# Moving the output-step matmuls behind the first expert tiles, hoisting set-up work on the vector engine, and loading the output row indices one chunk ahead

A Trainium2 kernel in raw Bass, reviewed for correctness before it was run.

## The reference

~~~python
import numpy as np
import jax
import jax.numpy as jnp
def _softmax(x, axis=-1):
    return jax.nn.softmax(x, axis=axis)
def _gelu(x):
    return jax.nn.gelu(x, approximate=True)
def _silu(x):
    return jax.nn.silu(x)
def _sigmoid(x):
    return jax.nn.sigmoid(x)
def _layernorm(x, axis=-1, eps=1e-05):
    m = jnp.mean(x, axis=axis, keepdims=True)
    v = jnp.var(x, axis=axis, keepdims=True)
    return (x - m) / jnp.sqrt(v + eps)
def _scatter_add(tgt, idx, src, axis=0):
    return tgt.at[idx].add(src)
def _segment_sum(src, seg, n):
    return jax.ops.segment_sum(src, seg, n)
kernel_name = 'mk_lm_tower_d1_tok_ids768_r4_bb73b2'
def setup_inputs(seed: int=0):
    np.random.seed(seed)
    _w = jnp.asarray
    def _rec_inputs():
        import jax
        import jax.numpy as jnp
        _rk = jax.random.key(seed)
        x = jax.random.randint(jax.random.fold_in(_rk, 1), (64, 128), 0, 12564, jnp.int32)
        return x
    x = _rec_inputs()
    def _L0_tok_setup():
        import jax, jax.numpy as jnp
        import numpy as np
        B, T, V, C = (8, 512, 50257, 192)
        def _rosa(x):
            Bx, Tx = x.shape
            eq = (x[:, :, None] == x[:, None, :]).astype(jnp.int32)
            def step(prev, eq_row):
                cur = (jnp.pad(prev[:, :-1], ((0, 0), (1, 0))) + 1) * eq_row
                return (cur, cur)
            init = jnp.zeros((Bx, Tx), jnp.int32)
            _, rows = jax.lax.scan(step, init, jnp.swapaxes(eq, 0, 1)[1:])
            L = jnp.swapaxes(jnp.concatenate([init[None], rows], axis=0), 0, 1)
            mask = jnp.tril(jnp.ones((Tx, Tx), dtype=bool), -1)
            j = jnp.arange(Tx, dtype=jnp.float32)
            TIE = 1e-05
            scored = jnp.where(mask[None], L.astype(jnp.float32) + j[None, None, :] * TIE, -1.0)
            best_j = jnp.argmax(scored, axis=2)
            pred_idx = jnp.minimum(best_j + 1, Tx - 1)
            preds = jnp.take_along_axis(x, pred_idx, axis=1)
            no_match = jnp.max(jnp.where(mask[None], L, 0), axis=2) == 0
            return jnp.where(no_match, -1, preds)
        key = jax.random.key(seed)
        k1, k2 = jax.random.split(key)
        idx = jax.random.randint(k1, (B, T), 0, V)
        emb = jax.random.normal(k2, (V, C), dtype=jnp.float32)
        return {'idx': idx, 'emb': emb}
    _L0_tok_all = _L0_tok_setup()
    _L0_tok_in = {k: v for k, v in _L0_tok_all.items() if k in ('emb',)}
    del _L0_tok_all
    def _L0_attn_setup():
        import jax, jax.numpy as jnp
        import numpy as np
        HIDDEN = 192
        HEADS = 8
        key = jax.random.key(seed)
        ks = jax.random.split(key, 5)
        b, n = (2, 256)
        x = jax.random.normal(ks[0], (b, n, HIDDEN), dtype=jnp.float32)
        W_qkv = jax.random.normal(ks[1], (HIDDEN, 3 * HIDDEN * HEADS), dtype=jnp.float32) * 0.02
        b_qkv = jnp.zeros((3 * HIDDEN * HEADS,), dtype=jnp.float32)
        W_proj = jax.random.normal(ks[2], (HEADS * HIDDEN, HIDDEN), dtype=jnp.float32) * 0.02
        b_proj = jnp.zeros((HIDDEN,), dtype=jnp.float32)
        return {'x': x, 'W_qkv': W_qkv, 'b_qkv': b_qkv, 'W_proj': W_proj, 'b_proj': b_proj}
    _L0_attn_all = _L0_attn_setup()
    _L0_attn_in = {k: v for k, v in _L0_attn_all.items() if k in ('W_qkv', 'b_qkv', 'W_proj', 'b_proj')}
    del _L0_attn_all
    def _L0_ffn_setup():
        import jax, jax.numpy as jnp
        import numpy as np
        CAPACITY_FACTOR = 1.25
        key = jax.random.key(seed)
        ks = jax.random.split(key, 5)
        B, S, D, F, E = (8, 512, 192, 768, 8)
        return {'x': jax.random.normal(ks[0], (B, S, D), jnp.float32), 'switch_w': jax.random.normal(ks[1], (D, E), jnp.float32) * 0.02, 'switch_b': jnp.zeros((E,), jnp.float32), 'w1': jax.random.normal(ks[2], (E, D, F), jnp.float32) * 0.02, 'b1': jnp.zeros((E, F), jnp.float32), 'w2': jax.random.normal(ks[3], (E, F, D), jnp.float32) * 0.02, 'b2': jnp.zeros((E, D), jnp.float32)}
    _L0_ffn_all = _L0_ffn_setup()
    _L0_ffn_in = {k: v for k, v in _L0_ffn_all.items() if k in ('switch_w', 'switch_b', 'w1', 'b1', 'w2', 'b2')}
    del _L0_ffn_all
    return {'x': x, 'L0_tok_emb': _L0_tok_in['emb'], 'L0_attn_W_qkv': _L0_attn_in['W_qkv'], 'L0_attn_b_qkv': _L0_attn_in['b_qkv'], 'L0_attn_W_proj': _L0_attn_in['W_proj'], 'L0_attn_b_proj': _L0_attn_in['b_proj'], 'L0_ffn_switch_w': _L0_ffn_in['switch_w'], 'L0_ffn_switch_b': _L0_ffn_in['switch_b'], 'L0_ffn_w1': _L0_ffn_in['w1'], 'L0_ffn_b1': _L0_ffn_in['b1'], 'L0_ffn_w2': _L0_ffn_in['w2'], 'L0_ffn_b2': _L0_ffn_in['b2']}
def reference(x, L0_tok_emb, L0_attn_W_qkv, L0_attn_b_qkv, L0_attn_W_proj, L0_attn_b_proj, L0_ffn_switch_w, L0_ffn_switch_b, L0_ffn_w1, L0_ffn_b1, L0_ffn_w2, L0_ffn_b2):
    import jax
    import jax.numpy as jnp
    def _L0_tok_ref(idx, emb):
        import jax, jax.numpy as jnp
        import numpy as np
        B, T, V, C = (8, 512, 50257, 192)
        def _rosa(x):
            Bx, Tx = x.shape
            eq = (x[:, :, None] == x[:, None, :]).astype(jnp.int32)
            def step(prev, eq_row):
                cur = (jnp.pad(prev[:, :-1], ((0, 0), (1, 0))) + 1) * eq_row
                return (cur, cur)
            init = jnp.zeros((Bx, Tx), jnp.int32)
            _, rows = jax.lax.scan(step, init, jnp.swapaxes(eq, 0, 1)[1:])
            L = jnp.swapaxes(jnp.concatenate([init[None], rows], axis=0), 0, 1)
            mask = jnp.tril(jnp.ones((Tx, Tx), dtype=bool), -1)
            j = jnp.arange(Tx, dtype=jnp.float32)
            TIE = 1e-05
            scored = jnp.where(mask[None], L.astype(jnp.float32) + j[None, None, :] * TIE, -1.0)
            best_j = jnp.argmax(scored, axis=2)
            pred_idx = jnp.minimum(best_j + 1, Tx - 1)
            preds = jnp.take_along_axis(x, pred_idx, axis=1)
            no_match = jnp.max(jnp.where(mask[None], L, 0), axis=2) == 0
            return jnp.where(no_match, -1, preds)
        p = _rosa(idx)
        out = emb[jnp.clip(p, 0)]
        return jnp.where((p == -1)[..., None], 0.0, out)
    def _L0_attn_ref(x, W_qkv, b_qkv, W_proj, b_proj):
        import jax, jax.numpy as jnp
        import numpy as np
        HIDDEN = 192
        HEADS = 8
        b, n, c = x.shape
        qkv = x @ W_qkv + b_qkv
        q, k, v = jnp.split(qkv, 3, axis=-1)
        q = q.reshape(b, HEADS, n, HIDDEN)
        k = k.reshape(b, HEADS, n, HIDDEN)
        v = v.reshape(b, HEADS, n, HIDDEN)
        energy = jnp.einsum('bhqd,bhkd->bhqk', q, k)
        scaling = jnp.float32(HIDDEN ** 0.5)
        attn = jax.nn.softmax(energy, axis=-1) / scaling
        out = jnp.einsum('bhal,bhlv->bhav', attn, v)
        out = out.reshape(b, n, HEADS * HIDDEN)
        return out @ W_proj + b_proj
    def _L0_ffn_ref(x, switch_w, switch_b, w1, b1, w2, b2):
        import jax, jax.numpy as jnp
        import numpy as np
        CAPACITY_FACTOR = 1.25
        B, S, D = x.shape
        E = w1.shape[0]
        xf = x.reshape(-1, D)
        N = xf.shape[0]
        capacity = int(CAPACITY_FACTOR * N / E)
        probs = jax.nn.softmax(xf @ switch_w + switch_b, axis=-1)
        prob_max = jnp.max(probs, axis=-1)
        routes = jnp.argmax(probs, axis=-1)
        sort_idx = jnp.lexsort((-prob_max, routes))
        counts = jnp.bincount(routes, length=E)
        starts = jnp.concatenate([jnp.zeros((1,), counts.dtype), jnp.cumsum(counts)[:-1]])
        rank_sorted = jnp.arange(N) - starts[routes[sort_idx]]
        rank = jnp.zeros((N,), jnp.int32).at[sort_idx].set(rank_sorted.astype(jnp.int32))
        keep = rank < capacity
        dest_e = jnp.where(keep, routes, E)
        dest_c = jnp.where(keep, rank, 0)
        buf = jnp.zeros((E + 1, capacity, D), xf.dtype).at[dest_e, dest_c].set(xf)
        h = jax.nn.gelu(jnp.einsum('ecd,edf->ecf', buf[:E], w1) + b1[:, None, :], approximate=False)
        o = jnp.einsum('ecf,efd->ecd', h, w2) + b2[:, None, :]
        y_exp = o[routes, dest_c]
        y = jnp.where(keep[:, None], y_exp, xf)
        out = y * prob_max[:, None]
        return out.reshape(B, S, D)
    h = _L0_tok_ref(x, L0_tok_emb)
    h = h + _L0_attn_ref(_layernorm(h, axis=-1), L0_attn_W_qkv, L0_attn_b_qkv, L0_attn_W_proj, L0_attn_b_proj)
    h = h + _L0_ffn_ref(_layernorm(h, axis=-1), L0_ffn_switch_w, L0_ffn_switch_b, L0_ffn_w1, L0_ffn_b1, L0_ffn_w2, L0_ffn_b2)
    return h
_drawn_inputs = setup_inputs
def setup_inputs(seed=0):
    import zlib
    import numpy as np
    out = dict(_drawn_inputs(seed))
    spreads = {'L0_attn_b_qkv': (0.0, 0.1),
     'L0_attn_b_proj': (0.0, 0.1),
     'L0_ffn_switch_b': (0.0, 0.1),
     'L0_ffn_b1': (0.0, 0.8),
     'L0_ffn_b2': (0.0, 0.276)}
    factors = {}
    for name, (base, spread) in spreads.items():
        noise = np.random.default_rng([zlib.crc32(name.encode()), seed]).standard_normal(out[name].shape)
        drawn = base * np.exp(spread * noise) if base else spread * noise
        out[name] = jnp.asarray(drawn.astype(out[name].dtype))
    for name, factor in factors.items():
        out[name] = (out[name] * factor).astype(out[name].dtype)
    return out
~~~

## The kernel before

This version passed the check below.

Parts that the change does not touch are left out, as marked.

~~~python
from contextlib import ExitStack
import concourse.bass as bass
from concourse import mybir
ALU = mybir.AluOpType
ACT = mybir.ActivationFunctionType
AX = mybir.AxisListType
F32 = mybir.dt.float32
BF16 = mybir.dt.bfloat16
I32 = mybir.dt.int32
P = 128
B, T = 64, 128
N = B * T
D = 192
HEADS = 8
HD = HEADS * D
DH = D // 2
GT = T // HEADS
G = N // GT
GC = G // P
CG = P // GT
UNIT = 4
CU = P // UNIT
BU = GT // UNIT
CHUNKS = (G + 1 + CG - 1) // CG
OC = BU * CHUNKS
COLS = 80
E = 8
F = 768
FC = F // P
CAP = int(1.25 * N / E)
TILES = (CHUNKS * P + E * (P - 1)) // P
FOUR = 4
PAIR = 2
PROBES = 28
SPLIT = (2, 3, 4, 5)
LEAST = SPLIT[-1] + 1
ROW = D + 4
FILLS = 8
FILLED = 4
EPS = 1e-5
NOWHERE = 65536.0
VOCAB_PAD = -1.0
assert TILES + FOUR <= COLS and CHUNKS + 1 + FOUR <= COLS
def build(nc, x, emb, w_qkv, b_qkv, w_proj, b_proj, sw, sb_, w1, b1, w2, b2, out):
    ctx = ExitStack()
    with ctx:
        def sb(name, shape, dt=F32):
            return ctx.enter_context(nc.sbuf_tensor(name, shape, dt))
        def sem(name):
            return ctx.enter_context(nc.semaphore(name))
        pred_d = nc.dram_tensor("pred_d", (N,), F32, kind="Internal").ap()
        prob_d = nc.dram_tensor("prob_d", (CHUNKS * CU, 2 * GT), F32, kind="Internal").ap()
        xh_d = nc.dram_tensor("xh_d", ((CHUNKS + FOUR) * P, 2 * D), F32, kind="Internal").ap()
        xs_d = nc.dram_tensor("xs_d", ((TILES + E + FOUR) * P, ROW), F32, kind="Internal").ap()
        o_d = nc.dram_tensor("o_d", ((CHUNKS + 1) * P, D), F32, kind="Internal").ap()
        v_d = nc.dram_tensor("v_d", (P, HD), F32, kind="Internal").ap()
# ... lines 57 to 66 left out
        WORK = 11264
# ... lines 68 to 72 left out
        iota_f = sb("iota_f", [P, P])
        iota_q = sb("iota_q", [P, CG, GT])
        iota_g = sb("iota_g", [P, GC])
        iota_z = sb("iota_z", [P, GT])
        iota_u = sb("iota_u", [P, CU, UNIT])
        iota_k = sb("iota_k", [P, GT])
        iota_k1 = sb("iota_k1", [P, GT])
        iota_o = sb("iota_o", [P, OC])
        iota_b = sb("iota_b", [UNIT, CHUNKS * CG])
        tok_of = sb("tok_of", [P, GC, GT])
        place_of = sb("place_of", [P, COLS])
        units = sb("units", [UNIT, HEADS, GT], BF16)
        others = sb("others", [UNIT, HEADS, GT], BF16)
        pred_base = sb("pred_base", [B, T])
        minus_half = sb("minus_half", [P, 1])
        match_j = sb("match_j", [P, B])
        pred_i = sb("pred_i", [P, COLS], I32)
        match_f = sb("match_f", [P, COLS])
        mult_c = sb("mult_c", [P, COLS])
        valid = sb("valid", [P, COLS])
        prob_c = sb("prob_c", [P, COLS])
        route_c = sb("route_c", [P, COLS])
        not_big = sb("not_big", [UNIT, CHUNKS * CG])
        out_tok = sb("out_tok", [P, OC], I32)
        out_place = sb("out_place", [P, OC + BU])
        out_keep = sb("out_keep", [P, OC + BU])
        slot_f = sb("slot_f", [P, COLS])
        slot_i = sb("slot_i", [P, COLS], I32)
        place_v = sb("place_v", [P, COLS])
        zero = sb("zero", [P, 2 * D])
        ones_b = sb("ones_b", [P, P], BF16)
        idx_4 = sb("idx_4", [P, BU], I32)
        idx_2 = idx_4[:, 0:PAIR]
        zroute = sb("zroute", [P, 1])
        left_f = sb("left_f", [P, 1])
        place_1 = sb("place_1", [P, 1])
        expert_i = sb("expert_i", [1, COLS], I32)
        zlist = sb("zlist", [P, 1])
        counts_i = sb("counts_i", [1, 3], I32)
        pick_c = sb("pick_c", [P, GC, COLS])
        classes = sb("classes", [P, 2, GC])
        act = sb("act", [P, GC])
        place_k = sb("place_k", [P, GC, GT])
        unit_i = sb("unit_i", [P, GC], I32)
        idx_a = sb("idx_a", [P, 1], I32)
        tid = sb("tid", [P, 1], I32)
        emb_t = sb("emb_t", [P, D])
        h_next = sb("h_next", [P, D])
# ... lines 121 to 129 left out
        rt = sb("rt", [P, 64])
        sm = sb("sm", [P, 4, CG])
        rk = sb("rk", [P, 24, GC])
        rki = sb("rki", [P, 6, GC], I32)
# ... lines 134 to 137 left out
        banks = [ctx.enter_context(nc.psum_tensor(f"bank{i}", [P, 512], F32)) for i in range(8)]
# ... lines 139 to 146 left out
        RB = 8
        NB = B // RB
# ... lines 149 to 151 left out
        XW = 2 * T + 2
        TR = GC * GT
# ... lines 154 to 369 left out
        def _(sp):
# ... lines 371 to 419 left out
            with sp.Fori(0, n, PAIR) as c:
                sp.wait_ge(s_sx_free, c + 1)
                sp.sem_inc(s_sp_steps, 1)
                sp.dma_start(sx[:, :, 0:D], xh_d[bass.ds(c * P, PAIR * P), 0:D].rearrange("(a p) d -> p a d", p=P)).then_inc(s_sx_in, 16)
            sp.wait_ge(s_slots_known, 1)
            m = sp.value_load(counts_i[0:1, 1:2], min_val=1, max_val=TILES)
            sp.wait_ge(s_xs_done, 1)
# ... lines 427 to 446 left out
        def _(pool):
# ... lines 448 to 535 left out
            for t in range(GC):
                pool.indirect_dma_start(full[:, t, :, :].rearrange("p w r -> p (w r)"), None, prob_d,
                                        bass.IndirectOffsetOnAxis(ap=unit_i[:, t:t + 1], axis=0)).then_inc(s_full_in, 16)
            pool.wait_ge(s_slots_known, 1)
            pool.wait_ge(s_xs_clear, n * 16 + 16 * (E + FOUR))
            pool.sem_inc(s_pool_steps, 1)
# ... lines 542 to 555 left out
            pool.sem_inc(s_pool_steps, 1)
            m = pool.value_load(counts_i[0:1, 1:2], min_val=1, max_val=TILES)
            with pool.Fori(0, m + 1) as t:
                pool.wait_ge(s_ob_ready, t + 1)
                pool.sem_inc(s_pool_steps, 1)
                pool.tensor_copy(place_1[:, :], pl[:, bass.ds(t, 1)])
                pool.drain()
                pool.tensor_scalar(idx_a[:, :], place_1[:, :], -1.0, NOWHERE, ALU.mult, ALU.add)
                pool.drain()
                pool.indirect_dma_start(o_d, bass.IndirectOffsetOnAxis(ap=idx_a[:, 0:1], axis=0), ob, None,
                                        bounds_check=CHUNKS * P - 1, oob_is_err=False).then_inc(s_o_out, 16)
                pool.wait_ge(s_o_out, t * 16 + 16)
                pool.sem_inc(s_ob_stored, 1)
            pool.sem_inc(s_o_done, 1)
            pool.wait_ge(s_fill_out, 16 * FILLS)
            pool.wait_ge(s_zt_ready, 1)
            pool.indirect_dma_start(out_groups, bass.IndirectOffsetOnAxis(ap=zs_i[:, 0:1], axis=0),
                                    zt[:, :, :].rearrange("p r d -> p (r d)"), None,
                                    bounds_check=G - 1, oob_is_err=False).then_inc(s_z_out, 16)
            with pool.Fori(0, n) as c:
                pool.tensor_copy(idx_4[:, :], out_tok[:, bass.ds(c * BU, BU)])
                pool.drain()
                for i in range(BU):
                    pool.wait_ge(s_y_ready, c * BU + i + 1)
                    pool.sem_inc(s_pool_steps, 1)
                    pool.indirect_dma_start(out_rows, bass.IndirectOffsetOnAxis(ap=idx_4[:, i:i + 1], axis=0), yo[:, i, :], None,
                                            bounds_check=N - 1, oob_is_err=False).then_inc(s_y_out, 16)
                pool.wait_ge(s_y_out, c * 64 + 64)
                pool.sem_inc(s_yo_free, 1)
            pool.wait_ge(s_z_out, 16)
            pool.nop()
        @block.scalar
        def _(se):
            se.dma_start(bproj_s[:, :], b_proj.rearrange("(o n) -> o n", o=1)).then_inc(s_small_in, 16)
            se.dma_start(wsw_s[0:DH, :, :], sw.rearrange("(h p) e -> p h e", h=2)).then_inc(s_small_in, 16)
            se.dma_start(wsw_s[DH:DH + 1, 0, :], sb_.rearrange("(o n) -> o n", o=1)).then_inc(s_small_in, 16)
            se.dma_start(wproj_s[:, :, :], w_proj.rearrange("(j p) d -> p j d", p=DH)).then_inc(s_wproj_in, 16)
            se.dma_start(w1_s[0:DH, 0, :, :], w1[:, 0:DH, :].rearrange("e p f -> p e f")).then_inc(s_w1_in, 16)
            se.dma_start(w1_s[0:DH, 1, :, :], w1[:, DH:D, :].rearrange("e p f -> p e f")).then_inc(s_w1_in, 16)
            se.dma_start(w1_s[DH:DH + 1, 0, :, :], b1.rearrange("(o e) f -> o e f", o=1)).then_inc(s_w1_in, 16)
            se.sem_inc(s_act_tiles, 9)
            se.wait_ge(s_counts, 1)
            n = se.value_load(counts_i[0:1, 0:1], min_val=1, max_val=CHUNKS)
            with se.Fori(0, n) as c:
                se.wait_ge(s_v_moved, c * 128 + 128)
# ... lines 601 to 604 left out
                for i in range(4):
                    k = 3 + 2 * i
                    se.wait_ge(s_tile_mm, c * 15 + k + 1)
                    se.copy(qt[:, i % 2, :, 4 * (i // 2):4 * (i // 2) + 4, :].rearrange("p g j r -> p j g r"),
                            mm[k % 4][0:DH, :].rearrange("p (j g r) -> p j g r", j=4, g=CG)).then_inc(s_act_tiles, 1)
                for half in range(2):
                    se.wait_ge(s_max_ready, c * 2 + half + 1)
                    for g in range(4 * half, 4 * half + 4):
                        last = se.activation(ex[:, g, :], ps_s[half][:, P * (g % 4):P * (g % 4 + 1)], ACT.Exp, bias=sm[:, 1, g:g + 1])
                    last.then_inc(s_exp_ready, 1)
                se.wait_ge(s_lmax_ready, c + 1)
                se.activation(rt[:, 8:16], ps_l, ACT.Exp, bias=rt[:, 1:2], accum_out=rt[:, 2:3]).then_inc(s_lexp_ready, 1)
                for half in range(2):
                    se.wait_ge(s_pt_mm, c * 2 + half + 1)
                    se.copy(pt[:, 4 * half:4 * half + 4, :].rearrange("p g a -> p (g a)"), ps_t[:, :]).then_inc(s_pt_ready, 1)
                for i in range(2):
                    k = 11 + 2 * i
# ... lines 622 to 625 left out
            se.activation(rt[:, 8:16], ps_l, ACT.Exp, bias=rt[:, 1:2], accum_out=rt[:, 2:3]).then_inc(s_lexp_ready, 1)
            se.wait_ge(s_slots_known, 1)
            m = se.value_load(counts_i[0:1, 1:2], min_val=1, max_val=TILES)
            def take_rows(t):
                se.wait_ge(s_gxt_mm, t + 1)
                se.copy(gxt[0:DH, :, :], ps_s[0][0:DH, 0:2 * P].rearrange("p (h t) -> p h t", h=2)).then_inc(s_gxt_ready, 1)
                se.copy(pl[:, bass.ds(t + 1, 1)], gx[:, D:D + 1]).then_inc(s_pl_ready, 1)
            def expert_row(t):
                se.wait_ge(s_o_mm, t + 1)
                se.wait_ge(s_ob_stored, t + 1)
                se.copy(ob, ps_y).then_inc(s_ob_ready, 1)
            se.wait_ge(s_gx_in, 16)
            se.wait_ge(s_ones_set, 1)
            take_rows(0)
            def experts_tile(t):
# ... lines 641 to 645 left out
                for i in range(2):
                    se.wait_ge(s_ht_mm, t * 2 + i + 1)
                    se.copy(ht[:, 3 * i:3 * i + 3, :].rearrange("p c t -> p (c t)"), mm[2 + i][:, 0:384]).then_inc(s_ht_act, 1)
            se.wait_ge(s_bz_ready, 1)
            with se.Fori(0, FILLED) as t:
# ... lines 651 to 659 left out
        def _(pe):
# ... lines 661 to 669 left out
            for t in range(GC):
                last = pe.matmul(mm[0][:, 3 * COLS:3 * COLS + 1], pick_z[:, t, :], ones[:, 0:1], start=t == 0, stop=t == GC - 1)
            last.then_inc(s_picks_mm, 1)
            pe.wait_ge(s_wqkv_in, 48)
            pe.wait_ge(s_wproj_in, 16)
# ... lines 675 to 683 left out
            LEFT = {k: k - 4 for k in range(4, 15)}
# ... lines 685 to 699 left out
            with pe.Fori(0, n) as c:
# ... lines 701 to 706 left out
                for i in range(8):
# ... lines 708 to 710 left out
                    for j in range(4):
# ... lines 712 to 714 left out
                        last = pe.matmul(o_, wqkv_s[0:DH, 1, a:a + DH], xt[0:DH, 1, :], start=False, stop=True)
                    last.then_inc(s_tile_mm, 1)
                pe.wait_ge(s_mdiag, c + 1)
                pe.wait_ge(s_pt_ready, c * 2 + 1)
                pe.matmul(ps_t[:, 0:P], ones[:, :], mdiag[:, :], start=True, stop=True).then_inc(s_mrow_mm, 1)
                pe.wait_ge(s_act_tiles, c * 9 + 16)
                pe.wait_ge(s_dve_tiles, c * 6 + 10)
                pe.wait_ge(s_sides, c + 1)
                for half in range(2):
                    for g in range(4 * half, 4 * half + 4):
# ... lines 725 to 728 left out
                        last = pe.matmul(o_, sides[:, g, :, :].rearrange("p j k -> p (j k)"),
                                         others[:, :, :].rearrange("p j k -> p (j k)"), start=False, stop=True)
                    last.then_inc(s_s_mm, 1)
                pe.wait_ge(s_xn_ready, c + 2)
                turn_rows(xn, ps_x, ps_x2).then_inc(s_xt_mm, 1)
# ... lines 734 to 736 left out
                for half in range(2):
                    pe.wait_ge(s_p_ready, c * 2 + half + 1)
                    pe.wait_ge(s_pt_ready, c * 2 + half + 1)
                    for g in range(4 * half, 4 * half + 4):
                        last = pe.transpose(ps_t[:, P * (g % 4):P * (g % 4 + 1)], ex[:, g, :], ident[:, :])
                    last.then_inc(s_pt_mm, 1)
                pe.wait_ge(s_v_moved, c * 128 + 256)
                for i in range(4):
# ... lines 745 to 748 left out
                    for g in range(4 * gq, 4 * gq + 4):
                        last = pe.matmul(mm[k % 4][0:DH, P * (g % 4):P * (g % 4 + 1)],
                                         vp[:, g, half * DH:(half + 1) * DH], pt[:, g, :], start=True, stop=True)
                    last.then_inc(s_tile_mm, 1)
                pe.wait_ge(s_act_tiles, c * 9 + 18)
                pe.wait_ge(s_dve_tiles, c * 6 + 12)
                pe.matmul(ps_y, ones[0:1, :], bproj_s[0:1, :], start=True, stop=False)
                for j in range(HEADS):
                    for half in range(2):
                        last = pe.matmul(ps_y, ot[:, half, j, :], wproj_s[:, 2 * j + half, :],
                                         start=False, stop=j == HEADS - 1 and half == 1)
                last.then_inc(s_y_mm, 1)
            router(n)
            pe.wait_ge(s_probT_ready, 1)
            pe.matmul(mm[0][:, 0:1], first[:, :], prob_c[:, 1:2], start=True, stop=True)
            pe.matmul(mm[0][:, 1:2], first[:, :], route_c[:, 1:2], start=True, stop=True).then_inc(s_p0_mm, 1)
            pe.transpose(mm[1][0:CHUNKS, 0:P], prob_c[:, 1:CHUNKS + 1], ident[:, :])
            pe.transpose(mm[1][0:CHUNKS, P:2 * P], route_c[:, 1:CHUNKS + 1], ident[:, :]).then_inc(s_probT_mm, 1)
            pe.wait_ge(s_eqc_ready, 1)
            half_e = E // 2
            for i in range(2):
                rows = eqc[:, half_e * i:half_e * (i + 1), :].rearrange("p e c -> p (e c)")
                pe.matmul(ps_s[i][:, 0:half_e * CHUNKS], before[:, :], rows, start=True, stop=True)
                last = pe.matmul(mm[2 + i][:, 0:half_e * CHUNKS], ones[:, :], rows, start=True, stop=True)
            last.then_inc(s_eqc_mm, 1)
            def probe(k):
                pe.wait_ge(s_hit_ready, k + 1)
                for i in range(8):
                    last = pe.matmul(ps_s[1][:, 0:E * 8], ones_b[:, :], hit[:, :, 8 * i:8 * i + 8], start=i == 0, stop=i == 7)
                last.then_inc(s_hit_mm, 1)
            pe.wait_ge(s_steps_ready, 1)
            for i, lhs in enumerate((pick_k, pick_s2)):
                for t in range(GC):
                    last = pe.matmul(mm[i][:, 0:OC], lhs[:, t, :], pick_o[:, t, :], start=t == 0, stop=t == GC - 1)
            last.then_inc(s_steps_mm, 1)
            pe.wait_ge(s_w1_in, 48)
            pe.wait_ge(s_w2_in, 16 * FC)
            pe.wait_ge(s_b2_in, 16)
            m = pe.value_load(counts_i[0:1, 1:2], min_val=1, max_val=TILES)
            def expert_out(t, e):
                pe.wait_ge(s_ob_stored, t + 1)
                pe.wait_ge(s_ht_act, t * 2 + 2)
                pe.matmul(ps_y, ones[0:1, :], b2_s[0:1, bass.ds(e, 1), :].rearrange("p e d -> p (e d)"), start=True, stop=False)
                for f in range(FC):
                    last = pe.matmul(ps_y, ht[:, f, :], w2_s[:, f, bass.ds(e, 1), :].rearrange("p e d -> p (e d)"), start=False, stop=f == FC - 1)
                last.then_inc(s_o_mm, 1)
            def experts_tile(t):
                e_before = pe.value_load(expert_i[0:1, bass.ds(t, 1)], min_val=0, max_val=E - 1)
                e = pe.value_load(expert_i[0:1, bass.ds(t + 1, 1)], min_val=0, max_val=E - 1)
                pe.wait_ge(s_gxt_ready, t + 1)
                for i in range(2):
                    fs = slice(384 * i, 384 * (i + 1))
                    pe.matmul(mm[i][:, 0:384], gxt[:, 0, :], w1_s[:, 0, bass.ds(e, 1), fs].rearrange("p e f -> p (e f)"), start=True, stop=False)
                    pe.matmul(mm[i][:, 0:384], gxt[0:DH, 1, :], w1_s[0:DH, 1, bass.ds(e, 1), fs].rearrange("p e f -> p (e f)"), start=False, stop=True).then_inc(s_h_mm, 1)
                expert_out(t, e_before)
                pe.wait_ge(s_gx_in, t * 16 + 32)
                turn_rows(gx, ps_s[0][:, 0:P], ps_s[0][:, P:2 * P]).then_inc(s_gxt_mm, 1)
                for i in range(2):
                    pe.wait_ge(s_hs_ready, t * 2 + i + 1)
                    for f in range(3):
                        last = pe.transpose(mm[2 + i][:, P * f:P * (f + 1)], hs[:, 384 * i + P * f:384 * i + P * (f + 1)], ident[:, :])
                    last.then_inc(s_ht_mm, 1)
            pe.wait_ge(s_steps_read, 1)
            pe.wait_ge(s_gx_in, 16)
            turn_rows(gx, ps_s[0][:, 0:P], ps_s[0][:, P:2 * P]).then_inc(s_gxt_mm, 1)
            with pe.Fori(0, SPLIT[0]) as t:
                experts_tile(t)
            probe(0)
            with pe.Fori(SPLIT[0], SPLIT[1]) as t:
                experts_tile(t)
            pe.wait_ge(s_above_ready, 1)
            pe.matmul(ps_t[:, 320:320 + E], ones[:, :], red, start=True, stop=True).then_inc(s_above_mm, 1)
            pe.wait_ge(s_left_known, 1)
            left = pe.value_load(counts_i[0:1, 2:3], min_val=1, max_val=PROBES)
            with pe.Fori(0, left) as k:
                probe(k + 1)
            with pe.Fori(SPLIT[1], SPLIT[2]) as t:
                experts_tile(t)
            pe.wait_ge(s_tie_ready, 1)
            pe.matmul(ps_t[:, 0:E], ones[:, :], red, start=True, stop=True)
            flat = trow[:, :, :].rearrange("p e t -> p (e t)")
            pe.matmul(ps_t[:, 64:64 + E * GC], before[:, :], flat, start=True, stop=True)
            pe.matmul(ps_t[:, 128:128 + E * GC], ones[:, :], flat, start=True, stop=True).then_inc(s_tie_mm, 1)
            with pe.Fori(SPLIT[2], SPLIT[3]) as t:
                experts_tile(t)
            pe.wait_ge(s_keep_ready, 1)
            pe.matmul(ps_t[:, 256:257], ones[:, :], keep_z[:, TR:TR + 1], start=True, stop=True)
            for t in range(GC):
                last = pe.matmul(ps_s[1][:, 0:OC], pick_k[:, t, :], pick_o[:, t, :], start=t == 0, stop=t == GC - 1)
            last.then_inc(s_keep_mm, 1)
            with pe.Fori(SPLIT[3], m) as t:
                experts_tile(t)
            e_last = pe.value_load(expert_i[0:1, bass.ds(m, 1)], min_val=0, max_val=E - 1)
            expert_out(m, e_last)
            def turn_selection(c):
                pe.wait_ge(s_selt_ready, c + 1)
                for i in range(BU):
                    last = pe.transpose(ps_t[:, P * i:P * (i + 1)], sel_t[:, i, :], ident[:, :])
                last.then_inc(s_sel_mm, 1)
            turn_selection(0)
            with pe.Fori(0, n) as c:
# ... lines 850 to 856 left out
        def _(dve):
# ... lines 858 to 891 left out
            def rows_of(a):
                return a.rearrange("p t r -> p (t r)")
            def over(a, dims):
                return a.to_broadcast([P] + dims)
            dve.memset(reset_g[:, :, :], 1.0)
# ... lines 897 to 955 left out
            dve.drain()
            def in_chunk(dst, values):
                def cells(a, n_):
                    return a[:, :, :].rearrange("p t (n k) -> p t n k", n=n_)
# ... lines 960 to 982 left out
            n = dve.value_load(counts_i[0:1, 0:1], min_val=1, max_val=CHUNKS)
            def norm(dst, src, s, count):
                then(dve.bn_stats(s[:, 0:6], src))
                dve.bn_aggr(s[:, 6:8], s[:, 0:6]).then_inc(s_var_ready, 1)
                dve.wait_ge(s_dev_ready, count)
                return dve.tensor_scalar(dst, src, s[:, 6:7], s[:, 8:9], ALU.subtract, ALU.mult)
            def turned(dst, src=ps_m[:, D:D + 2 * P]):
                return dve.tensor_copy(dst[0:DH, :, :], src[0:DH, :].rearrange("p (h t) -> p h t", h=2))
            def embed(c, count):
# ... lines 992 to 1010 left out
            with dve.Fori(0, n) as c:
# ... lines 1012 to 1014 left out
                for i in range(4):
                    k = 4 + 2 * i
                    dve.wait_ge(s_tile_mm, c * 15 + k + 1)
                    dve.tensor_copy(kt[:, i % 2, :, 4 * (i // 2):4 * (i // 2) + 4, :].rearrange("p g j r -> p j g r"),
                                    mm[k % 4][0:DH, :].rearrange("p (j g r) -> p j g r", j=4, g=CG)).then_inc(s_dve_tiles, 1)
                    if i == 1:
                        embed(c + 1, c * 2 + 2)
                dve.wait_ge(s_mrow_mm, c + 1)
                dve.tensor_copy(mrow[:, :], ps_t[:, 0:P]).then_inc(s_mrow_ready, 1)
                for half in range(2):
                    gs = slice(4 * half, 4 * half + 4)
                    dve.wait_ge(s_s_mm, c * 2 + half + 2)
                    then(dve.tensor_reduce(sm[:, 0, gs], ps_s[half][:, :].rearrange("p (g l) -> p g l", g=4), AX.X, ALU.max))
                    dve.tensor_scalar(sm[:, 1, gs], sm[:, 0, gs], -1.0, None, ALU.mult).then_inc(s_max_ready, 1)
                dve.wait_ge(s_xt_mm, c + 2)
                turned(xt).then_inc(s_xt_ready, 1)
                for half in range(2):
                    gs = slice(4 * half, 4 * half + 4)
                    dve.wait_ge(s_exp_ready, c * 2 + half + 1)
                    then(dve.tensor_tensor(ex[:, gs, :].rearrange("p g (j k) -> p g j k", j=HEADS), ex[:, gs, :].rearrange("p g (j k) -> p g j k", j=HEADS),
                                           over(mrow[:, GT * 4 * half:GT * 4 * (half + 1)].rearrange("p (g o k) -> p g o k", g=4, o=1), [4, HEADS, GT]), ALU.mult))
                    then(dve.tensor_reduce(sm[:, 2, gs], ex[:, gs, :], AX.X, ALU.add))
                    then(dve.tensor_scalar(sm[:, 3, gs], sm[:, 2, gs], 1e-30, float(D) ** 0.5, ALU.max, ALU.mult))
                    then(dve.reciprocal(sm[:, 3, gs], sm[:, 3, gs]))
                    if half == 0:
# ... lines 1040 to 1042 left out
                                      ALU.mult).then_inc(s_p_ready, 1)
                route_tail(c)
                for i in range(2):
                    k = 12 + 2 * i
                    dve.wait_ge(s_tile_mm, c * 15 + k + 1)
                    dve.tensor_copy(ot[:, 1, :, 64 * i:64 * i + 64].rearrange("p j (g r) -> p g j r", r=GT),
                                    mm[k % 4][0:DH, :].rearrange("p (g j r) -> p g j r", g=4, j=HEADS)).then_inc(s_dve_tiles, 1)
                dve.wait_ge(s_y_mm, c + 2)
                dve.wait_ge(s_xf_out, c * 16 + 16)
                then(dve.tensor_tensor(h1, h_cur[:, :], ps_y, ALU.add))
                norm(xf, h1, st2, c * 2 + 3).then_inc(s_xf_ready, 1)
            dve.wait_ge(s_xft_mm, n + 1)
            turned(xft).then_inc(s_xft_ready, 1)
            route_tail(n)
            dve.drain().then_inc(s_probT_ready, 1)
            dve.wait_ge(s_probT_mm, 1)
            dve.memset(pT[:, :, :], 0.0)
            dve.drain()
            then(dve.tensor_copy(pT[:, :, 0:P], mm[1][0:CHUNKS, 0:2 * P].rearrange("p (w m) -> p w m", w=2)))
            for i in range(2):
                windows = bass.AP(area, pT_at + (P + GT) * i, [[2 * 3 * HD, CHUNKS], [UNIT, CU], [1, GT]])
                dve.tensor_copy(pTx[:, :, i, :], windows)
            dve.drain().then_inc(s_probT_ready, 1)
            def by_t(a):
                return a.rearrange("p (t r) -> p t r", t=GC)
            def by_group(dst, values):
                return dve.tensor_tensor(dst[:, :, :].rearrange("p t (q r) -> p t q r", q=CG), pick_u[:, :, :].rearrange("p t (q r) -> p t q r", q=CG),
                                         over(values.rearrange("p t (o r) -> p t o r", o=1), [GC, CG, GT]), ALU.mult)
            rc = route_c[:, 1:CHUNKS + 1]
            for e in range(E):
                dve.scalar_tensor_tensor(out=eqc[:, e, :], in0=rc, scalar=float(e), in1=valid[:, 0:CHUNKS], op0=ALU.is_equal, op1=ALU.mult)
            dve.memset(reset_c[:, :, :], 1.0)
            dve.memset(reset_r[:, :, :], 1.0)
            dve.drain().then_inc(s_eqc_ready, 1)
            dve.memset(reset_c[:, :, 0:1], 0.0)
            dve.memset(reset_r[:, :, 0:1], 0.0)
            dve.wait_ge(s_p0_mm, 1)
            dve.wait_ge(s_zrow_in, 16)
            dve.tensor_copy(zroute[:, :], mm[0][:, 1:2])
            then(dve.tensor_copy(p0, mm[0][:, 0:1]))
            dve.scalar_tensor_tensor(out=bz, in0=xh0[:, 0:D], scalar=p0, in1=xh0[:, D:2 * D], op0=ALU.mult, op1=ALU.add).then_inc(s_bz_ready, 1)
            dve.wait_ge(s_eqc_mm, 1)
            he = E // 2
            for i in range(2):
                dve.tensor_copy(csum[:, he * i:he * (i + 1), :].rearrange("p e c -> p (e c)"), mm[2 + i][:, 0:he * CHUNKS])
            dve.drain()
            then(dve.tensor_tensor_scan(cinc[:, :, :].rearrange("p e c -> p (e c)"), reset_c[:, :, :].rearrange("p e c -> p (e c)"),
                                        csum[:, :, :].rearrange("p e c -> p (e c)"), 0.0, ALU.mult, ALU.add))
            tot = cinc[:, :, CHUNKS - 1]
            dve.tensor_scalar(tl_i[:, 0, :], tot, float(P - 1), None, ALU.add)
            then(dve.tensor_tensor(posn[:, :, :], cinc[:, :, :], csum[:, :, :], ALU.subtract))
            then(dve.tensor_scalar(tl_i[:, 0, :], tl_i[:, 0, :], 7, None, ALU.arith_shift_right))
            then(dve.tensor_copy(tl[:, 0, :], tl_i[:, 0, :]))
            then(dve.tensor_tensor_scan(tl[:, 1, :], ones[:, 0:E], tl[:, 0, :], 0.0, ALU.mult, ALU.add))
            dve.tensor_scalar(counts_i[0:1, 1:2], tl[0:1, 1, E - 1:E], float(LEAST), None, ALU.max)
            then(dve.tensor_tensor(tl[:, 2, :], tl[:, 1, :], tl[:, 0, :], ALU.subtract))
            then(dve.tensor_scalar(tl[:, 3, :], tl[:, 2, :], float(P), None, ALU.mult))
            then(dve.tensor_tensor(tcmp[:, :, :], tl[0:1, 2, :].rearrange("p (o e) -> p o e", o=1).to_broadcast([1, TILES, E]),
                                   iota_f[0:1, 0:TILES].rearrange("p (t o) -> p t o", o=1).to_broadcast([1, TILES, E]), ALU.is_le))
# ... lines 1102 to 1104 left out
            for i in range(2):
                es = slice(he * i, he * (i + 1))
                dve.tensor_tensor(posn[:, es, :], posn[:, es, :], ps_s[i][:, 0:he * CHUNKS].rearrange("p (e c) -> p e c", e=he), ALU.add)
            dve.drain()
            then(dve.tensor_tensor(posn[:, :, :], posn[:, :, :], eqc[:, :, :], ALU.mult))
            dve.memset(slot_f[:, :], 0.0)
            dve.drain()
            then(dve.tensor_reduce(slot_f[:, 0:CHUNKS], posn[:, :, :].rearrange("p e c -> p c e"), AX.X, ALU.add))
            then(dve.tensor_copy(slot_i[:, :], slot_f[:, :]))
            dve.tensor_tensor(slot_i[:, :], slot_f[:, :], place_v[:, :], ALU.add)
            dve.drain()
            dve.sem_inc(s_slots_known, 1)
            then(dve.scalar_tensor_tensor(out=by_t(slot_v), in0=over(rk[:, 16, :].rearrange("p (t o) -> p t o", o=1), [GC, GT]), scalar=float(UNIT),
                                          in1=place_k[:, :, :], op0=ALU.mult, op1=ALU.add))
            for t in range(GC):
                dve.tensor_scalar(pick_u[:, t, :], flat_q, rk[:, 19, t:t + 1], None, ALU.is_equal)
                dve.tensor_scalar(pick_o[:, t, :], iota_o[:, :], rk[:, 20, t:t + 1], None, ALU.is_equal)
            dve.drain()
            by_group(pick_k, tok_of[:, :, :])
            by_group(pick_s2, by_t(slot_v))
            dve.drain().then_inc(s_steps_ready, 1)
            dve.wait_ge(s_steps_mm, 1)
            dve.tensor_scalar(out_tok[:, :], mm[0][:, 0:OC], -1.0, NOWHERE, ALU.mult, ALU.add)
            dve.memset(out_place[:, OC:OC + BU], 0.0)
            dve.memset(out_keep[:, OC:OC + BU], 0.0)
            dve.tensor_copy(out_place[:, 0:OC], mm[1][:, 0:OC]).then_inc(s_steps_read, 1)
            dve.memset(gxt[DH:DH + 1, 0, :], 1.0)
            dve.memset(ht[:, :, :], 0.0)
            dve.memset(pl[:, :], 0.0)
            dve.drain().then_inc(s_ones_set, 1)
            dve.sem_inc(s_ht_act, 2)
            dve.wait_ge(s_full_in, 16 * GC)
            then(dve.tensor_tensor(at_place, over(place_k[:, :, :].rearrange("p t (r o) -> p (t r) o", o=1), [TR, GT]),
                                   over(k_row, [TR, GT]), ALU.is_equal))
            fp = keep_z[:, 0:TR]
            fr = keep
            for i, dst in enumerate((fp, fr)):
                then(dve.tensor_tensor(at_work.rearrange("p (t r) k -> p t r k", t=GC), at_place.rearrange("p (t r) k -> p t r k", t=GC),
                                       over(full[:, :, i, :].rearrange("p t (o k) -> p t o k", o=1), [GC, GT, GT]), ALU.mult))
                then(dve.tensor_reduce(dst, at_work, AX.X, ALU.add))
            for e in range(E):
                dve.tensor_scalar(member[:, e, :], fr, float(e), None, ALU.is_equal)
                dve.scalar_tensor_tensor(out=score[:, e, :], in0=fr, scalar=float(e), in1=fp, op0=ALU.is_equal, op1=ALU.mult)
            dve.memset(thr, 0.0)
            dve.memset(step, 1.0)
            dve.drain()
            def per_expert(a):
                return a.rearrange("p (e o) -> p e o", o=1).to_broadcast([P, E, TR])
            def mark(count_from):
                return dve.tensor_tensor(hit[:, :, :], score[:, :, :], per_expert(count_from), ALU.is_ge).then_inc(s_hit_ready, 1)
            def take(count):
                dve.wait_ge(s_hit_mm, count)
                then(dve.tensor_reduce(red, ps_s[1][:, 0:E * 8].rearrange("p (e n) -> p e n", e=E), AX.X, ALU.add))
                then(dve.scalar_tensor_tensor(out=cand, in0=red, scalar=float(CAP), in1=cand, op0=ALU.is_ge, op1=ALU.mult))
                then(dve.tensor_tensor(thr, thr, cand, ALU.max))
            then(dve.tensor_scalar(cand, iota_f[:, 0:E], zroute[:, :], None, ALU.is_equal))
            then(dve.tensor_scalar(cand, cand, p0, None, ALU.mult))
            then(dve.tensor_scalar(rem, cand, 0.0, 2.0, ALU.is_equal, ALU.mult))
            then(dve.tensor_tensor(cand, cand, rem, ALU.add))
            mark(cand)
# ... lines 1165 to 1168 left out
            dve.wait_ge(s_above_mm, 1)
            then(dve.tensor_scalar(rem, ps_t[:, 320:320 + E], float(CAP), None, ALU.is_gt))
            then(dve.tensor_reduce(left_f[:, :], rem, AX.X, ALU.max))
            dve.tensor_scalar(rem[:, 0:1], left_f[:, :], float(PROBES - 1), 1.0, ALU.mult, ALU.add)
# ... lines 1173 to 1219 left out
            def select(c, count):
                dve.tensor_copy(step_cols[:, 0, :], out_place[:, bass.ds(c * BU, BU)])
                then(dve.tensor_copy(step_cols[:, 1, :], out_keep[:, bass.ds(c * BU, BU)]))
                for i in range(BU):
                    last = dve.tensor_scalar(sel_t[:, i, :], iota_f[:, :], step_cols[:, 0, i:i + 1], None, ALU.is_equal)
                last.then_inc(s_selt_ready, 1)
                dve.wait_ge(s_sel_mm, count)
                dve.tensor_copy(sel[:, :, :].rearrange("p s m -> p (s m)"), ps_t[:, :]).then_inc(s_sel_ready, 1)
            def both_rows(c, count):
                dve.wait_ge(s_cx_in, count)
# ... lines 1230 to 1241 left out
            with dve.Fori(0, n) as c:
                dve.wait_ge(s_yo_free, c + 1)
                for i in range(BU):
                    dve.wait_ge(s_row_mm, c * BU + i + 1)
                    then(dve.tensor_copy(yo[:, i, :], mm[i][:, 0:D]))
                    dve.scalar_tensor_tensor(out=yo[:, i, :], in0=mm[i][:, D:2 * D], scalar=step_cols[:, 1, i:i + 1], in1=yo[:, i, :],
# ... lines 1248 to 1252 left out
_INS = ["x", "L0_tok_emb", "L0_attn_W_qkv", "L0_attn_b_qkv", "L0_attn_W_proj", "L0_attn_b_proj",
        "L0_ffn_switch_w", "L0_ffn_switch_b", "L0_ffn_w1", "L0_ffn_b1", "L0_ffn_w2", "L0_ffn_b2"]
def kernel(**inputs):
# ... lines 1256 to 1260 left out
    for name in _INS:
        a = _np.ascontiguousarray(inputs[name])
        arrays[f"in_{name}"] = a
        args.append(nc.dram_tensor(f"in_{name}", a.shape, mybir.dt.from_np(a.dtype), kind="ExternalInput").ap())
    args.append(nc.dram_tensor("out_0", (B, T, D), F32, kind="ExternalOutput").ap())
# ... lines 1266 to 1269 left out
~~~

## The change

The change shortens the stretch between routing and the first expert tile. The vector engine publishes the expert-membership table before it builds the probability windows, and it clears the expert buffers earlier. The tensor engine starts expert tiles as soon as the slots are known and runs the output-step matmuls after two tiles, in `ps_t` and `ps_s[1]` instead of `mm[0]` and `mm[1]`. The pool engine fetches each chunk's row indices before that chunk's rows are ready, with four spare columns in `out_tok` for the last fetch.

~~~diff
--- before.py
+++ after.py
@@ -92,9 +92,9 @@
         valid = sb("valid", [P, COLS])
         prob_c = sb("prob_c", [P, COLS])
         route_c = sb("route_c", [P, COLS])
         not_big = sb("not_big", [UNIT, CHUNKS * CG])
-        out_tok = sb("out_tok", [P, OC], I32)
+        out_tok = sb("out_tok", [P, OC + BU], I32)
         out_place = sb("out_place", [P, OC + BU])
         out_keep = sb("out_keep", [P, OC + BU])
         slot_f = sb("slot_f", [P, COLS])
         slot_i = sb("slot_i", [P, COLS], I32)
@@ -567,22 +567,24 @@
                 pool.wait_ge(s_o_out, t * 16 + 16)
                 pool.sem_inc(s_ob_stored, 1)
             pool.sem_inc(s_o_done, 1)
             pool.wait_ge(s_fill_out, 16 * FILLS)
+            pool.tensor_copy(idx_4[:, :], out_tok[:, 0:BU])
+            pool.drain()
             pool.wait_ge(s_zt_ready, 1)
             pool.indirect_dma_start(out_groups, bass.IndirectOffsetOnAxis(ap=zs_i[:, 0:1], axis=0),
                                     zt[:, :, :].rearrange("p r d -> p (r d)"), None,
                                     bounds_check=G - 1, oob_is_err=False).then_inc(s_z_out, 16)
             with pool.Fori(0, n) as c:
-                pool.tensor_copy(idx_4[:, :], out_tok[:, bass.ds(c * BU, BU)])
-                pool.drain()
                 for i in range(BU):
                     pool.wait_ge(s_y_ready, c * BU + i + 1)
                     pool.sem_inc(s_pool_steps, 1)
                     pool.indirect_dma_start(out_rows, bass.IndirectOffsetOnAxis(ap=idx_4[:, i:i + 1], axis=0), yo[:, i, :], None,
                                             bounds_check=N - 1, oob_is_err=False).then_inc(s_y_out, 16)
                 pool.wait_ge(s_y_out, c * 64 + 64)
                 pool.sem_inc(s_yo_free, 1)
+                pool.tensor_copy(idx_4[:, :], out_tok[:, bass.ds(c * BU + BU, BU)])
+                pool.drain()
             pool.wait_ge(s_z_out, 16)
             pool.nop()
         @block.scalar
         def _(se):
@@ -775,13 +777,8 @@
                 pe.wait_ge(s_hit_ready, k + 1)
                 for i in range(8):
                     last = pe.matmul(ps_s[1][:, 0:E * 8], ones_b[:, :], hit[:, :, 8 * i:8 * i + 8], start=i == 0, stop=i == 7)
                 last.then_inc(s_hit_mm, 1)
-            pe.wait_ge(s_steps_ready, 1)
-            for i, lhs in enumerate((pick_k, pick_s2)):
-                for t in range(GC):
-                    last = pe.matmul(mm[i][:, 0:OC], lhs[:, t, :], pick_o[:, t, :], start=t == 0, stop=t == GC - 1)
-            last.then_inc(s_steps_mm, 1)
             pe.wait_ge(s_w1_in, 48)
             pe.wait_ge(s_w2_in, 16 * FC)
             pe.wait_ge(s_b2_in, 16)
             m = pe.value_load(counts_i[0:1, 1:2], min_val=1, max_val=TILES)
@@ -807,13 +804,18 @@
                     pe.wait_ge(s_hs_ready, t * 2 + i + 1)
                     for f in range(3):
                         last = pe.transpose(mm[2 + i][:, P * f:P * (f + 1)], hs[:, 384 * i + P * f:384 * i + P * (f + 1)], ident[:, :])
                     last.then_inc(s_ht_mm, 1)
-            pe.wait_ge(s_steps_read, 1)
+            pe.wait_ge(s_slots_known, 1)
             pe.wait_ge(s_gx_in, 16)
             turn_rows(gx, ps_s[0][:, 0:P], ps_s[0][:, P:2 * P]).then_inc(s_gxt_mm, 1)
             with pe.Fori(0, SPLIT[0]) as t:
                 experts_tile(t)
+            pe.wait_ge(s_steps_ready, 1)
+            for dst, lhs in ((ps_t, pick_k), (ps_s[1], pick_s2)):
+                for t in range(GC):
+                    last = pe.matmul(dst[:, 0:OC], lhs[:, t, :], pick_o[:, t, :], start=t == 0, stop=t == GC - 1)
+            last.then_inc(s_steps_mm, 1)
             probe(0)
             with pe.Fori(SPLIT[0], SPLIT[1]) as t:
                 experts_tile(t)
             pe.wait_ge(s_above_ready, 1)
@@ -1054,29 +1056,35 @@
             dve.wait_ge(s_xft_mm, n + 1)
             turned(xft).then_inc(s_xft_ready, 1)
             route_tail(n)
             dve.drain().then_inc(s_probT_ready, 1)
-            dve.wait_ge(s_probT_mm, 1)
-            dve.memset(pT[:, :, :], 0.0)
-            dve.drain()
-            then(dve.tensor_copy(pT[:, :, 0:P], mm[1][0:CHUNKS, 0:2 * P].rearrange("p (w m) -> p w m", w=2)))
-            for i in range(2):
-                windows = bass.AP(area, pT_at + (P + GT) * i, [[2 * 3 * HD, CHUNKS], [UNIT, CU], [1, GT]])
-                dve.tensor_copy(pTx[:, :, i, :], windows)
-            dve.drain().then_inc(s_probT_ready, 1)
             def by_t(a):
                 return a.rearrange("p (t r) -> p t r", t=GC)
             def by_group(dst, values):
                 return dve.tensor_tensor(dst[:, :, :].rearrange("p t (q r) -> p t q r", q=CG), pick_u[:, :, :].rearrange("p t (q r) -> p t q r", q=CG),
                                          over(values.rearrange("p t (o r) -> p t o r", o=1), [GC, CG, GT]), ALU.mult)
             rc = route_c[:, 1:CHUNKS + 1]
             for e in range(E):
                 dve.scalar_tensor_tensor(out=eqc[:, e, :], in0=rc, scalar=float(e), in1=valid[:, 0:CHUNKS], op0=ALU.is_equal, op1=ALU.mult)
+            dve.drain().then_inc(s_eqc_ready, 1)
+            dve.wait_ge(s_probT_mm, 1)
+            dve.memset(pT[:, :, :], 0.0)
+            dve.drain()
+            then(dve.tensor_copy(pT[:, :, 0:P], mm[1][0:CHUNKS, 0:2 * P].rearrange("p (w m) -> p w m", w=2)))
+            for i in range(2):
+                windows = bass.AP(area, pT_at + (P + GT) * i, [[2 * 3 * HD, CHUNKS], [UNIT, CU], [1, GT]])
+                dve.tensor_copy(pTx[:, :, i, :], windows)
+            dve.drain().then_inc(s_probT_ready, 1)
             dve.memset(reset_c[:, :, :], 1.0)
             dve.memset(reset_r[:, :, :], 1.0)
-            dve.drain().then_inc(s_eqc_ready, 1)
+            dve.drain()
             dve.memset(reset_c[:, :, 0:1], 0.0)
             dve.memset(reset_r[:, :, 0:1], 0.0)
+            dve.memset(gxt[DH:DH + 1, 0, :], 1.0)
+            dve.memset(ht[:, :, :], 0.0)
+            dve.memset(pl[:, :], 0.0)
+            dve.drain().then_inc(s_ones_set, 1)
+            dve.sem_inc(s_ht_act, 2)
             dve.wait_ge(s_p0_mm, 1)
             dve.wait_ge(s_zrow_in, 16)
             dve.tensor_copy(zroute[:, :], mm[0][:, 1:2])
             then(dve.tensor_copy(p0, mm[0][:, 0:1]))
@@ -1123,17 +1131,14 @@
             by_group(pick_k, tok_of[:, :, :])
             by_group(pick_s2, by_t(slot_v))
             dve.drain().then_inc(s_steps_ready, 1)
             dve.wait_ge(s_steps_mm, 1)
-            dve.tensor_scalar(out_tok[:, :], mm[0][:, 0:OC], -1.0, NOWHERE, ALU.mult, ALU.add)
+            dve.tensor_scalar(out_tok[:, 0:OC], ps_t[:, 0:OC], -1.0, NOWHERE, ALU.mult, ALU.add)
+            dve.tensor_copy(out_place[:, 0:OC], ps_s[1][:, 0:OC])
+            dve.memset(out_tok[:, OC:OC + BU], 0)
             dve.memset(out_place[:, OC:OC + BU], 0.0)
             dve.memset(out_keep[:, OC:OC + BU], 0.0)
-            dve.tensor_copy(out_place[:, 0:OC], mm[1][:, 0:OC]).then_inc(s_steps_read, 1)
-            dve.memset(gxt[DH:DH + 1, 0, :], 1.0)
-            dve.memset(ht[:, :, :], 0.0)
-            dve.memset(pl[:, :], 0.0)
-            dve.drain().then_inc(s_ones_set, 1)
-            dve.sem_inc(s_ht_act, 2)
+            dve.drain()
             dve.wait_ge(s_full_in, 16 * GC)
             then(dve.tensor_tensor(at_place, over(place_k[:, :, :].rearrange("p t (r o) -> p (t r) o", o=1), [TR, GT]),
                                    over(k_row, [TR, GT]), ALU.is_equal))
             fp = keep_z[:, 0:TR]
~~~

## The check

The check is the build for the chip, then a run in the instruction-level simulator with its race detector on. The run must end, and the outputs must be finite and agree with the reference within bounds. The ways it can end:

A. it passes
B. a data race: two accesses to the same memory (SBUF, PSUM or DRAM) that nothing orders, a PSUM bank conflict among them
C. a semaphore race: a wait that different increments can meet, or an increment or clear that is not ordered with a wait and can change what the wait sees
D. deadlock or hang: instructions wait on each other for ever, whether the build finds the cycle, the simulator stops, or the run times out
E. NaN or inf turns up in an output or on the way
F. wrong values: finite, but they differ from the reference by more than the check allows
G. a read of memory that was never written or still holds another tile's data, or an access out of bounds
H. the build refuses the kernel: no space, an operand or instruction that the hardware rules do not allow, or a check of the builder such as low-precision accumulation
I. the chip stops the program with an error

## The review, before the run

**Least trusted: the tensor engine's load of `m`.** Before the change, `pe.wait_ge(s_steps_ready, 1)` and the step matmuls stood ahead of `m = pe.value_load(counts_i[0:1, 1:2], min_val=1, max_val=TILES)`. The vector engine raises `s_steps_ready` well after it writes `counts_i[0:1, 1:2]`, so the load was ordered.

That block has now moved behind the first `Fori`. After `last.then_inc(s_eqc_mm, 1)`, only the waits on `s_w1_in`, `s_w2_in` and `s_b2_in` precede the load. These are weight arrivals. The w1 loads are issued at the start of the scalar program, and nothing shown ties any of the three to the tile count.

The replacement `pe.wait_ge(s_slots_known, 1)` stands after the two `def`s, so it runs after `m` has been read. It protects `expert_i` and `ps_s[0]`, but not `m`.

The writer is `dve.tensor_scalar(counts_i[0:1, 1:2], tl[0:1, 1, E - 1:E], ...)`. It runs after `dve.wait_ge(s_eqc_mm, 1)`, two `csum` copies, a scan, a shift and another scan. The tensor engine's last signal before its load is `s_eqc_mm` itself, which releases the writer but does not cover the later load. So the read and the write have no order in either direction.

In time the read should come first, on a column that no shown line has written. SP, scalar and pool each wait on `s_slots_known` before loading the same word. The detector should report the pair at the vector write. A check on the garbage value against 1..72 could stop the run sooner.

**Step matmuls in the new banks.** OC is 4 * 65 = 260 fp32 columns, which fits one bank. The vector engine's earlier reads of `ps_s[1]` precede `s_slots_known`. Expert tiles use `mm[0..3]`, `ps_s[0]` and `ps_y`, so scalar reads do not meet `ps_t` or `ps_s[1]`. `probe(0)` overwrites `ps_s[1]` only after `s_hit_ready`, which follows the vector reads and their drain. Safe.

**First expert tile.** Vector reads of `mm[0..3]` and `ps_s[0..1]` come before `dve.sem_inc(s_slots_known, 1)`. The new wait therefore covers bank reuse.

**Deadlock.** The vector engine now waits on `s_steps_mm` across two expert tiles. Those tiles need SP, scalar and pool, which use `s_slots_known`, `s_ones_set` and `s_bz_ready`, all raised earlier. No cycle is visible. `s_steps_read` loses both its shown wait and its shown increment.

**Early `s_eqc_ready`.** The tensor engine raises `s_probT_mm` before it waits on `s_eqc_ready`, and the vector engine raises `s_eqc_ready` before it waits on `s_probT_mm`. This is consistent. The eqc matmuls write `ps_s` and `mm[2..3]`, while the vector engine reads `mm[1]`.

**`s_ht_act` and `s_ones_set`.** The counts are unchanged: the seed of 2 meets `t * 2 + 2` at t = 0.

**Index prefetch.** The last fetch starts at column 64 * 4 + 4 = 260 and ends at 264 = OC + BU, and the tail is set to 0. `idx_4` is overwritten only after `s_y_out` reaches `c * 64 + 64`, which is four scatters of 16. The first fetch follows the pool's expert loop of at least 7 trips. Tiles from the third on lie behind `s_hit_ready`, so the `out_tok` write is ordered transitively.

**Aliasing.** `gxt`, `ht` and `pl` are cleared earlier, `eqc` is written before `pT`, and `pick_s2` must survive two expert tiles. The overlay offsets are not shown, so an overlap cannot be excluded. This is a secondary risk.

**Numerics.** The arithmetic is the same; only the order and the banks change.

Chances: A 7, B 56, C 2, D 5, E 2, F 5, G 18, H 2, I 3.

Forecast: B.

## The result

The version read memory that it had not written, or went out of bounds.

~~~text
RuntimeError: Attempt to read data for sbuf tensor counts_i (id: 54) accessed memory that's uninitialized
~~~

## The repair

A later version passed the same check. Against the failing version:

~~~diff
--- before.py
+++ after.py
@@ -775,18 +775,19 @@
             last.then_inc(s_eqc_mm, 1)
             def probe(k):
                 pe.wait_ge(s_hit_ready, k + 1)
                 for i in range(8):
                     last = pe.matmul(ps_s[1][:, 0:E * 8], ones_b[:, :], hit[:, :, 8 * i:8 * i + 8], start=i == 0, stop=i == 7)
                 last.then_inc(s_hit_mm, 1)
             pe.wait_ge(s_w1_in, 48)
             pe.wait_ge(s_w2_in, 16 * FC)
             pe.wait_ge(s_b2_in, 16)
+            pe.wait_ge(s_slots_known, 1)
             m = pe.value_load(counts_i[0:1, 1:2], min_val=1, max_val=TILES)
             def expert_out(t, e):
                 pe.wait_ge(s_ob_stored, t + 1)
                 pe.wait_ge(s_ht_act, t * 2 + 2)
                 pe.matmul(ps_y, ones[0:1, :], b2_s[0:1, bass.ds(e, 1), :].rearrange("p e d -> p (e d)"), start=True, stop=False)
                 for f in range(FC):
                     last = pe.matmul(ps_y, ht[:, f, :], w2_s[:, f, bass.ds(e, 1), :].rearrange("p e d -> p (e d)"), start=False, stop=f == FC - 1)
                 last.then_inc(s_o_mm, 1)
             def experts_tile(t):
@@ -799,19 +800,18 @@
                     pe.matmul(mm[i][:, 0:384], gxt[0:DH, 1, :], w1_s[0:DH, 1, bass.ds(e, 1), fs].rearrange("p e f -> p (e f)"), start=False, stop=True).then_inc(s_h_mm, 1)
                 expert_out(t, e_before)
                 pe.wait_ge(s_gx_in, t * 16 + 32)
                 turn_rows(gx, ps_s[0][:, 0:P], ps_s[0][:, P:2 * P]).then_inc(s_gxt_mm, 1)
                 for i in range(2):
                     pe.wait_ge(s_hs_ready, t * 2 + i + 1)
                     for f in range(3):
                         last = pe.transpose(mm[2 + i][:, P * f:P * (f + 1)], hs[:, 384 * i + P * f:384 * i + P * (f + 1)], ident[:, :])
                     last.then_inc(s_ht_mm, 1)
-            pe.wait_ge(s_slots_known, 1)
             pe.wait_ge(s_gx_in, 16)
             turn_rows(gx, ps_s[0][:, 0:P], ps_s[0][:, P:2 * P]).then_inc(s_gxt_mm, 1)
             with pe.Fori(0, SPLIT[0]) as t:
                 experts_tile(t)
             pe.wait_ge(s_steps_ready, 1)
             for dst, lhs in ((ps_t, pick_k), (ps_s[1], pick_s2)):
                 for t in range(GC):
                     last = pe.matmul(dst[:, 0:OC], lhs[:, t, :], pick_o[:, t, :], start=t == 0, stop=t == GC - 1)
             last.then_inc(s_steps_mm, 1)
~~~

## Which parts matter

Each of these was run through the same check:

- only the part of the repair at lines 784 to 784 (from `m = pe.value_load(counts_i[0:1, 1:2], min_val=1, max_val=TILES)`) of the failing version: passed the check
- only the part of the repair at lines 808 to 808 (from `pe.wait_ge(s_slots_known, 1)`) of the failing version: read memory that it had not written, or went out of bounds, as before

## Why

**The fault.** The tensor engine reads the tile count before the vector engine has written it. The read is `m = pe.value_load(counts_i[0:1, 1:2], min_val=1, max_val=TILES)`. The only shown write of that word is `dve.tensor_scalar(counts_i[0:1, 1:2], tl[0:1, 1, E - 1:E], float(LEAST), None, ALU.max)`.

**Why the old version was ordered.** There, `pe.wait_ge(s_steps_ready, 1)` and the step matmuls stood ahead of the load. The vector engine raises `s_steps_ready` after it writes the count and after `dve.sem_inc(s_slots_known, 1)`. The wait was written for the matmul operands, but it also ordered the load.

**What the change did.** It moved that wait and the matmuls behind `with pe.Fori(0, SPLIT[0]) as t:` and left the load in place. Between `last.then_inc(s_eqc_mm, 1)` and the load, the tensor engine now waits only on `s_w1_in`, `s_w2_in` and `s_b2_in`. These are named for weight arrivals and say nothing of the count. The new `pe.wait_ge(s_slots_known, 1)` is the right semaphore in the wrong place, because it comes after the load in code order.

**The order of events.** The vector engine reaches `dve.wait_ge(s_eqc_mm, 1)` and only then makes two `csum` copies, a scan, an add, a subtraction, a shift, a copy and a second scan. The write of `counts_i[0:1, 1:2]` follows those. The tensor engine has only the three weight waits to pass after raising `s_eqc_mm`, so its load came first.

The change also raises `s_eqc_ready` before the vector engine builds `pT`. This lets the tensor engine reach the load earlier still. It can widen the gap but does not create it.

The simulator stopped at the read: "Attempt to read data for sbuf tensor counts_i (id: 54) accessed memory that's uninitialized". The load executed before any write, so no conflicting pair of accesses had formed and no race report came first.

**The repair.** It does two things:

- It inserts `pe.wait_ge(s_slots_known, 1)` directly before the load. The vector engine raises that semaphore after the write of the count and after a `dve.drain()`, so the load now follows the write. The run with this part alone passed. It is a cure, since it restores the missing order.
- It removes the later `pe.wait_ge(s_slots_known, 1)` before the first `turn_rows(gx, ...)`. The run with this part alone failed as before. Once the earlier wait stands, the later one is already satisfied, so removing it only tidies the code.

The earlier wait still covers what the later one covered: the loads of `expert_i` and the reuse of `ps_s[0]` and `mm[0..3]` come after it in tensor-engine order.

**Not involved.** The wider `out_tok`, the pool engine's index prefetch, the step matmuls in `ps_t` and `ps_s[1]`, and the hoisted memsets all remain in the version that passed.

**What is not settled.** The message names the tensor but neither the column nor the engine. The run with the one added wait ties it to this load.

## On a chip

Yes, it can do harm on a chip: the tensor engine could take a stale word as `m`, run a different number of expert tiles from the scalar and pool engines, which load the count after `s_slots_known`, and then hang or produce wrong rows. This rests on the code and on the Trainium skill's architecture page, which says that engines run in parallel and synchronise only through semaphores; it was not run on a chip.

## The review in hindsight

The review found the cause and put it first: the load of `m` lost its order when the step block moved, and the new wait stands after the load. It also gave the right timing: "In time the read should come first, on a column that no shown line has written."

It then chose another letter. The step that went wrong is "The detector should report the pair at the vector write." This assumed that the run would get past the read to the write. By the review's own timing the word was unwritten at the read, and a read of unwritten memory is itself a failure, which comes before any pair of accesses exists. Placing the two possible reports in that same time order would have moved the weight from B (56) to G (18).

Its other closures agree with the later version that passed, including the bank moves, the seed of `s_ht_act` and the 264-column prefetch bound.

## What to carry to other kernels

When a wait is moved later in an engine's stream, list every instruction that used to stand behind it, register loads of counts and indices included, and find for each one a remaining wait that covers its data. Within its own engine's code, a wait orders only the instructions that follow it, so a wait with the right semaphore does nothing for a load a few lines above it. For an unordered read and write, work out which comes first: if the read precedes the first write ever made to those bytes, the run can stop there as an uninitialised read before any race is reported.
